# A change to a kernel

A Trainium2 kernel in raw Bass. Each change is traced through the code before it is run; then its result is given, and at the end why.

## The inputs

From the reference program:

~~~python
kernel_name = 'mk_xattn_seq_d1_seqx_r2_d9de99'
~~~

The reference program's inputs, by name, type and shape:

~~~text
x: float32 [16, 512, 1024]
ctx_2048: float32 [16, 512, 1024]
L0_xattn_theta_w: float32 [256, 512]
L0_xattn_theta_b: float32 [256]
L0_xattn_phi_w: float32 [256, 512]
L0_xattn_phi_b: float32 [256]
L0_xattn_g_w: float32 [256, 512]
L0_xattn_g_b: float32 [256]
L0_xattn_w_w: float32 [512, 256]
L0_xattn_w_b: float32 [512]
L0_xattn_bn_gamma: float32 [512]
L0_xattn_bn_beta: float32 [512]
L0_xattn_bn_mean: float32 [512]
L0_xattn_bn_var: float32 [512]
~~~

## The kernel

This version passes the check below.

~~~python
from contextlib import ExitStack
import concourse.bass as bass
from concourse import mybir
F32 = mybir.dt.float32
F32R = mybir.dt.float32r
BF16 = mybir.dt.bfloat16
ALU = mybir.AluOpType
ACT = mybir.ActivationFunctionType
P = 128
EPS = 1e-5
def xattn_kernel(nc, x, ctx_in, theta_w, theta_b, phi_w, phi_b, g_w, g_b, w_w, w_b,
                 bn_gamma, bn_beta, bn_mean, bn_var, out):
    B, C, N = x.shape
    CI = theta_w.shape[0]
    KC = C // P
    KI = CI // P
    HALF = 512
    NH = N // HALF
    CH = N // P
    QT = 4
    QN = N // QT
    NK = C // 32
    RING = 4
    assert CH * 32 == QN and NH * HALF == N
    ROW0 = [sum((KC - r) * P for r in range(i)) for i in range(KC)]
    UPPER = ROW0[-1] + P
    BANK_OF_ROW = [0, 1, 2, 2]
    BANK_SPAN = [(ROW0[0], ROW0[1]), (ROW0[1], ROW0[2]), (ROW0[2], UPPER)]
    LOWER = [(3, 2), (2, 1), (3, 1), (1, 0), (2, 0), (3, 0)]
    T_BANK = [0, 1, 2, 0]
    Q_BANK = [1, 2]
    T_ORDER = [3, 2, 1, 0]
    NW = 5
    SETUP_GROUPS = 10
    G_S, G_LOW, G_TH, G_OUT = 0, 1, 3, 7
    GROUPS = G_OUT + KC * NH
    def seq(b, pos):
        return b * GROUPS + (SETUP_GROUPS + pos)
    with ExitStack() as ctx:
        def sb(name, shape, dt=F32):
            return ctx.enter_context(nc.sbuf_tensor(name, shape, dt))
        def sem(name):
            return ctx.enter_context(nc.semaphore(name))
        x_sb = [sb(f"x_sb{p}", [P, KC, N]) for p in range(2)]
        ctx_sb = sb("ctx_sb", [P, NK, QN])
        ctxT = sb("ctxT", [P, RING, C])
        ctxT_hi = sb("ctxT_hi", [P, CH, C], F32R)
        ctxT_lo = sb("ctxT_lo", [P, CH, C], F32R)
        x_hi = sb("x_hi", [P, KC, N], F32R)
        x_lo = sb("x_lo", [P, KC, N], F32R)
        th_hi = sb("th_hi", [P, KI, N], F32R)
        th_lo = sb("th_lo", [P, KI, N], F32R)
        gram_hi = sb("gram_hi", [P, UPPER], F32R)
        gram_lo = sb("gram_lo", [P, UPPER], F32R)
        low_hi = sb("low_hi", [P, len(LOWER), P], F32R)
        low_lo = sb("low_lo", [P, len(LOWER), P], F32R)
        stage = sb("stage", [P, UPPER])
        t_hi = sb("t_hi", [P, KC, CI], F32R)
        t_lo = sb("t_lo", [P, KC, CI], F32R)
        q_hi = sb("q_hi", [P, KI, C], F32R)
        q_lo = sb("q_lo", [P, KI, C], F32R)
        wt_hi = sb("wt_hi", [P, KC, CI], F32R)
        wt_lo = sb("wt_lo", [P, KC, CI], F32R)
        wp_hi = sb("wp_hi", [P, KC, CI], F32R)
        wp_lo = sb("wp_lo", [P, KC, CI], F32R)
        z_hi = sb("z_hi", [P, KC, C], F32R)
        z_lo = sb("z_lo", [P, KC, C], F32R)
        phi_nat = sb("phi_nat", [P, KI, C])
        zb_row = sb("zb_row", [P, C])
        bp_row = sb("bp_row", [P, CI])
        ctx_sum = sb("ctx_sum", [P, C])
        sum_hi = sb("sum_hi", [P, C], F32R)
        sum_lo = sb("sum_lo", [P, C], F32R)
        ident = sb("ident", [P, P])
        ones_r = sb("ones_r", [P, P], F32R)
        junk = sb("junk", [P, KI, C], BF16)
        s_col = sb("s_col", [P, KC])
        p1_raw = sb("p1_raw", [P, KI])
        p1 = sb("p1", [P, KI])
        vec_rows = sb("vec_rows", [5 * KC + 3 * KI, P])
        vec_cols = sb("vec_cols", [P, 5 * KC + 3 * KI])
        bt_col, bp_col, bg_col = (vec_cols[:, 5 * KC + i * KI:5 * KC + (i + 1) * KI] for i in range(3))
        nbp_col = sb("nbp_col", [P, KI])
        tmp = sb("tmp", [P, 8, KC])
        const = sb("const", [P, KC])
        scale = sb("scale", [P, KC])
        g_nat = x_sb[1][:, 0, :].rearrange("p (k c) -> p k c", k=KI)
        w_nat = x_sb[1][:, 1, :].rearrange("p (m c) -> p m c", m=KC)
        ws_nat = x_sb[1][:, 2, :].rearrange("p (m c) -> p m c", m=KC)
        wsT = x_sb[1][:, 3, :].rearrange("p (k o) -> p k o", k=KI)
        theta_nat = stage[:, 0:KI * C].rearrange("p (k c) -> p k c", k=KI)
        bg_wide = stage[:, KI * C:KI * C + KI * P].rearrange("p (k c) -> p k c", k=KI)
        gbank = [ctx.enter_context(nc.psum_tensor(f"gbank{i}", [P, HALF], F32)) for i in range(3)]
        wbank = [ctx.enter_context(nc.psum_tensor(f"wbank{i}", [P, HALF], F32)) for i in range(NW)]
        def bank(pos):
            return wbank[(SETUP_GROUPS + pos) % NW]
        in_w1, in_w2, in_w3, in_vec, in_bp = (sem(n) for n in ("in_w1", "in_w2", "in_w3", "in_vec", "in_bp"))
        in_w4 = sem("in_w4")
        in_ctx = sem("in_ctx")
        in_x = [sem(f"in_x{p}") for p in range(2)]
        stored = sem("stored")
        ident_done, ones_done = sem("ident_done"), sem("ones_done")
        vec_step = sem("vec_step")
        vec_turned = sem("vec_turned")
        root_done = sem("root_done")
        wide_done = sem("wide_done")
        zb_done, zb_taken = sem("zb_done"), sem("zb_taken")
        split_hi = sem("split_hi")
        ctxT_made = sem("ctxT_made")
        ctxT_hi_made = sem("ctxT_hi_made")
        ctxT_lo_made = sem("ctxT_lo_made")
        ctxT_used = sem("ctxT_used")
        sum_split = sem("sum_split")
        x_hi_made, x_lo_made = sem("x_hi_made"), sem("x_lo_made")
        gram_chunk = sem("gram_chunk")
        gram_row = sem("gram_row")
        gram_f32 = sem("gram_f32")
        gram_hi_made, gram_lo_made = sem("gram_hi_made"), sem("gram_lo_made")
        low_hi_made, low_lo_made = sem("low_hi_made"), sem("low_lo_made")
        s_made = sem("s_made")
        th_hi_made, th_lo_made = sem("th_hi_made"), sem("th_lo_made")
        t_done, t_taken, t_hi_made, t_lo_made = (sem(n) for n in ("t_done", "t_taken", "t_hi_made", "t_lo_made"))
        q_done, q_taken, q_hi_made, q_lo_made = (sem(n) for n in ("q_done", "q_taken", "q_hi_made", "q_lo_made"))
        work_done = sem("work_done")
        work_free = sem("work_free")
        out_made = sem("out_made")
        def f(ap):
            return ap.bitcast(F32)
        def upper(tile, j, i):
            at = ROW0[j] + (i - j) * P
            return tile[:, at:at + P]
        def gram_block(up, low, j, i):
            return upper(up, j, i) if j <= i else low[:, LOWER.index((j, i)), :]
        def batches(eng, body):
            with_pairs = (B - 2) // 2
            with eng.Fori(0, with_pairs) as t:
                body(2 * t, t, 0, True, True)
                body(2 * t + 1, t, 1, True, True)
            body(B - 2, B // 2 - 1, 0, True, False)
            body(B - 1, B // 2 - 1, 1, False, False)
        block = ctx.enter_context(nc.Block())
        @block.sync
        def _(sp):
            def load_ctx(b):
                src = ctx_in[b].rearrange("(k q) (a n) -> a q k n", q=32, a=QT)
                for a in range(QT):
                    sp.dma_start(ctx_sb[32 * a:32 * a + 32, :, :], src[a]).then_inc(in_ctx, 16)
            def load_x(b, par):
                sp.dma_start(x_sb[par][:, :, :], x[b].rearrange("(m p) n -> p m n", p=P)).then_inc(in_x[par], 16)
            sp.dma_start(w_nat, w_w.rearrange("(m p) c -> p m c", p=P)).then_inc(in_w1, 16)
            row = 0
            for v in (w_b, bn_gamma, bn_beta, bn_mean, bn_var, theta_b, phi_b, g_b):
                rows = v.shape[0] // P
                sp.dma_start(vec_rows[row:row + rows, :], v.rearrange("(m p) -> m p", p=P)).then_inc(in_vec, 16)
                row += rows
            sp.dma_start(g_nat, g_w.rearrange("(k p) c -> p k c", p=P)).then_inc(in_w2, 16)
            load_ctx(0)
            sp.dma_start(phi_nat[:, :, :], phi_w.rearrange("(k p) c -> p k c", p=P)).then_inc(in_w3, 16)
            sp.dma_start(theta_nat, theta_w.rearrange("(k p) c -> p k c", p=P)).then_inc(in_w4, 16)
            sp.dma_start(bp_row[:, :], phi_b.partition_broadcast(P)).then_inc(in_bp, 16)
            load_x(0, 0)
            sp.wait_ge(ctxT_made, CH)
            load_ctx(1)
            sp.wait_ge(work_done, SETUP_GROUPS - 4)
            sp.wait_ge(zb_done, 1)
            load_x(1, 1)
            def body(b, half, par, nxt, nxt2):
                if nxt2:
                    sp.wait_ge(ctxT_made, CH * b + 2 * CH)
                    load_ctx(b + 2)
                for m in range(KC):
                    sp.wait_ge(out_made, b * (KC * NH) + NH * (m + 1))
                    sp.dma_start(out[b].rearrange("(m p) n -> m p n", p=P)[m], x_sb[par][:, m, :]).then_inc(stored, 16)
                if nxt2:
                    sp.wait_ge(stored, b * (16 * KC) + 16 * KC)
                    load_x(b + 2, par)
            batches(sp, body)
            sp.wait_ge(stored, 16 * KC * B)
        @block.gpsimd
        def _(pool):
            nc.gpsimd.memset(ident[:, :], 0.0).then_inc(ident_done, 1)
            pool.wait_ge(ident_done, 1)
            nc.gpsimd.affine_select(out=ident[:, :], in_=ident[:, :], compare_op=ALU.not_equal, fill=1.0, base=0,
                                    pattern=[[-1, P]], channel_multiplier=1).then_inc(ident_done, 1)
            nc.gpsimd.memset(ones_r[:, :].bitcast(F32), 1.0).then_inc(ones_done, 1)
            def prep_ctx(b):
                for c in range(CH):
                    src = ctxT[:, c % RING, :]
                    pool.wait_ge(ctxT_hi_made, CH * b + (c + 1))
                    nc.gpsimd.tensor_tensor(ctxT_lo[:, c, :], src, f(ctxT_hi[:, c, :]),
                                            ALU.subtract).then_inc(ctxT_lo_made, 1)
                    if c == 0:
                        nc.gpsimd.tensor_copy(ctx_sum[:, :], src).then_inc(ctxT_used, 1)
                    else:
                        pool.wait_ge(ctxT_used, CH * b + c)
                        if c == CH - 1:
                            nc.gpsimd.tensor_tensor(sum_hi[:, :], ctx_sum[:, :], src, ALU.add).then_inc(sum_split, 1)
                        nc.gpsimd.tensor_tensor(ctx_sum[:, :], ctx_sum[:, :], src, ALU.add).then_inc(ctxT_used, 1)
                pool.wait_ge(ctxT_used, CH * b + CH)
                pool.wait_ge(sum_split, 2 * b + 1)
                nc.gpsimd.tensor_tensor(sum_lo[:, :], ctx_sum[:, :], f(sum_hi[:, :]), ALU.subtract).then_inc(sum_split, 1)
            def prep_x(b, par):
                for k in range(KC):
                    pool.wait_ge(x_hi_made, KC * b + (k + 1))
                    nc.gpsimd.tensor_tensor(x_lo[:, k, :], x_sb[par][:, k, :], f(x_hi[:, k, :]),
                                            ALU.subtract).then_inc(x_lo_made, 1)
            prep_ctx(0)
            prep_x(0, 0)
            def body(b, half, par, nxt, nxt2):
                if nxt:
                    prep_ctx(b + 1)
                    prep_x(b + 1, 1 - par)
            batches(pool, body)
        @block.scalar
        def _(act):
            def hi(dst, src, sem_):
                nc.scalar.activation(dst, src, ACT.Copy).then_inc(sem_, 1)
            def ctx_hi(b, c):
                act.wait_ge(ctxT_made, CH * b + (c + 1))
                hi(ctxT_hi[:, c, :], ctxT[:, c % RING, :], ctxT_hi_made)
            def prep_x(b, half, par):
                act.wait_ge(in_x[par], 16 * half + 16)
                for k in range(KC):
                    hi(x_hi[:, k, :], x_sb[par][:, k, :], x_hi_made)
            act.wait_ge(vec_step, 2)
            nc.scalar.activation(tmp[:, 1, :], tmp[:, 0, :], ACT.Sqrt).then_inc(root_done, 1)
            for c in range(CH):
                ctx_hi(0, c)
            for g in range(KC):
                act.wait_ge(work_done, 3 + g)
                hi(z_hi[:, g, :], wbank[(2 + g) % NW][:, :], split_hi)
            for g, dst in ((6, wp_hi[:, 0:2, :]), (7, wp_hi[:, 2:4, :]), (8, wt_hi[:, 0:2, :]), (9, wt_hi[:, 2:4, :])):
                act.wait_ge(work_done, g + 1)
                hi(dst, wbank[g % NW][:, :].rearrange("p (k c) -> p k c", k=2), split_hi)
            prep_x(0, 0, 0)
            def body(b, half, par, nxt, nxt2):
                if nxt:
                    for c in range(CH - 1):
                        act.wait_ge(gram_chunk, (CH - 1) * b + (c + 1))
                        ctx_hi(b + 1, c)
                for i, (a, z) in enumerate(BANK_SPAN):
                    act.wait_ge(gram_row, 3 * b + (i + 1))
                    hi(stage[:, a:z], gbank[i][:, 0:z - a], gram_f32)
                if nxt:
                    ctx_hi(b + 1, CH - 1)
                for g in range(2):
                    act.wait_ge(work_done, seq(b, G_LOW + g + 1))
                    hi(low_hi[:, 3 * g:3 * g + 3, :],
                       bank(G_LOW + g)[:, 0:3 * P].rearrange("p (j c) -> p j c", j=3), low_hi_made)
                def theta(m):
                    for h in range(NH):
                        act.wait_ge(work_done, seq(b, G_TH + NH * m + h + 1))
                        nc.scalar.activation(th_hi[:, m, h * HALF:(h + 1) * HALF], bank(G_TH + NH * m + h)[:, :],
                                             ACT.Identity, bias=bt_col[:, m:m + 1]).then_inc(th_hi_made, 1)
                theta(0)
                for r, m in enumerate(T_ORDER):
                    act.wait_ge(t_taken, KC * b + (r + 1))
                    hi(t_hi[:, m, :], stage[:, r * CI:(r + 1) * CI], t_hi_made)
                for k in range(KI):
                    act.wait_ge(q_taken, KI * b + (k + 1))
                    hi(q_hi[:, k, :], stage[:, k * C:(k + 1) * C], q_hi_made)
                theta(1)
                if nxt:
                    prep_x(b + 1, half + (1 if par else 0), 1 - par)
            batches(act, body)
        @block.vector
        def _(dve):
            steps = [0]
            def chain(ins):
                steps[0] += 1
                ins.then_inc(vec_step, 1)
                dve.wait_ge(vec_step, steps[0])
            def transpose_chunk(b, c, free):
                if free:
                    dve.wait_ge(ctxT_used, CH * b + (c + 1 - RING))
                nc.vector.transpose(ctxT[:, c % RING, :].rearrange("p (k q) -> p k q", q=32),
                                    ctx_sb[:, :, 32 * c:32 * c + 32]).then_inc(ctxT_made, 1)
            dve.wait_ge(vec_turned, 1)
            chain(nc.vector.tensor_copy(vec_cols[:, :], gbank[1][:, 0:5 * KC + 3 * KI]))
            wb_, gamma_, beta_, mean_, var_ = (vec_cols[:, i * KC:(i + 1) * KC] for i in range(5))
            ve, root, r0, r2, r3, r4, wm = (tmp[:, i, :] for i in range(7))
            chain(nc.vector.tensor_scalar(ve, var_, EPS, None, ALU.add))
            dve.wait_ge(root_done, 1)
            chain(nc.vector.reciprocal(r0, root))
            chain(nc.vector.tensor_tensor(r2, r0, r0, ALU.mult))
            chain(nc.vector.tensor_tensor(r3, r2, ve, ALU.mult))
            chain(nc.vector.tensor_scalar(r4, r3, -0.5, 1.5, ALU.mult, ALU.add))
            chain(nc.vector.tensor_tensor(r2, r0, r4, ALU.mult))
            chain(nc.vector.tensor_tensor(scale[:, :], r2, gamma_, ALU.mult))
            chain(nc.vector.tensor_tensor(wm, wb_, mean_, ALU.subtract))
            chain(nc.vector.tensor_tensor(r3, wm, scale[:, :], ALU.mult))
            chain(nc.vector.tensor_tensor(const[:, :], r3, beta_, ALU.add))
            nc.vector.tensor_scalar(nbp_col[:, :], bp_col[:, :], float(N), None, ALU.mult).then_inc(wide_done, 1)
            dve.wait_ge(in_w1, 16)
            for m in range(KC):
                nc.vector.tensor_scalar(ws_nat[:, m, :], w_nat[:, m, :], scale[:, m:m + 1], 1.0 / N,
                                        ALU.mult, ALU.mult).then_inc(wide_done, 1)
            dve.wait_ge(ones_done, 1)
            for k in range(KI):
                nc.vector.tensor_scalar(bg_wide[:, k, :], f(ones_r[:, :]), bg_col[:, k:k + 1], None,
                                        ALU.mult).then_inc(wide_done, 1)
            for k in range(KI):
                dve.wait_ge(work_done, k + 1)
                nc.vector.tensor_copy(wsT[:, k, :], wbank[k][:, :]).then_inc(work_free, 1)
            dve.wait_ge(in_ctx, 16 * QT)
            for c in range(CH):
                transpose_chunk(0, c, c >= RING)
            for g in range(KC):
                dve.wait_ge(split_hi, g + 1)
                nc.vector.tensor_tensor(z_lo[:, g, :], wbank[(2 + g) % NW][:, :], f(z_hi[:, g, :]),
                                        ALU.subtract).then_inc(work_free, 1)
            dve.wait_ge(zb_done, 1)
            nc.vector.tensor_copy(zb_row[:, :], gbank[0][:, :]).then_inc(zb_taken, 1)
            for g, dh, dl in ((6, wp_hi[:, 0:2, :], wp_lo[:, 0:2, :]), (7, wp_hi[:, 2:4, :], wp_lo[:, 2:4, :]),
                              (8, wt_hi[:, 0:2, :], wt_lo[:, 0:2, :]), (9, wt_hi[:, 2:4, :], wt_lo[:, 2:4, :])):
                dve.wait_ge(split_hi, g - 1)
                nc.vector.tensor_tensor(dl, wbank[g % NW][:, :].rearrange("p (k c) -> p k c", k=2), f(dh),
                                        ALU.subtract).then_inc(work_free, 1)
            dve.wait_ge(in_bp, 16)
            def body(b, half, par, nxt, nxt2):
                dve.wait_ge(work_done, seq(b, G_S + 1))
                s_all = bank(G_S)
                for i in range(KC):
                    nc.vector.tensor_tensor_reduce(junk[:, 0, i * P:(i + 1) * P], s_all[:, i * P:(i + 1) * P], ident[:, :], 1.0, 0.0,
                                                   ALU.mult, ALU.add, s_col[:, i:i + 1]).then_inc(s_made, 1)
                for k in range(KI):
                    if k == 1:
                        dve.wait_ge(s_made, 7 * b + KC)
                    ins = nc.vector.tensor_tensor_reduce(junk[:, 1 - k, :], s_all[:, :], phi_nat[:, k, :], 1.0, 0.0,
                                                         ALU.mult, ALU.add, p1_raw[:, k:k + 1])
                    ins.then_inc(s_made, 1)
                dve.wait_ge(s_made, 7 * b + 6)
                nc.vector.tensor_tensor(p1[:, :], p1_raw[:, :], nbp_col[:, :], ALU.add).then_inc(s_made, 1)
                dve.wait_ge(s_made, 7 * b + 7)
                dve.sem_inc(work_free, 1)
                if nxt:
                    dve.wait_ge(in_ctx, b * (16 * QT) + 32 * QT)
                    for c in range(CH):
                        transpose_chunk(b + 1, c, True)
                for i, (a, z) in enumerate(BANK_SPAN):
                    dve.wait_ge(gram_f32, 3 * b + (i + 1))
                    nc.vector.tensor_copy(gram_hi[:, a:z], stage[:, a:z]).then_inc(gram_hi_made, 1)
                    dve.wait_ge(gram_hi_made, 3 * b + (i + 1))
                    nc.vector.tensor_tensor(gram_lo[:, a:z], stage[:, a:z], f(gram_hi[:, a:z]),
                                            ALU.subtract).then_inc(gram_lo_made, 1)
                for g in range(2):
                    dve.wait_ge(low_hi_made, 2 * b + (g + 1))
                    nc.vector.tensor_tensor(low_lo[:, 3 * g:3 * g + 3, :],
                                            bank(G_LOW + g)[:, 0:3 * P].rearrange("p (j c) -> p j c", j=3),
                                            f(low_hi[:, 3 * g:3 * g + 3, :]),
                                            ALU.subtract).then_inc(low_lo_made, 1)
                    dve.wait_ge(low_lo_made, 2 * b + (g + 1))
                    dve.sem_inc(work_free, 1)
                def theta(m):
                    for h in range(NH):
                        dve.wait_ge(th_hi_made, KI * NH * b + (NH * m + h + 1))
                        cols = slice(h * HALF, (h + 1) * HALF)
                        nc.vector.scalar_tensor_tensor(out=th_lo[:, m, cols], in0=bank(G_TH + NH * m + h)[:, :],
                                                       scalar=bt_col[:, m:m + 1], in1=f(th_hi[:, m, cols]),
                                                       op0=ALU.add, op1=ALU.subtract).then_inc(th_lo_made, 1)
                theta(0)
                def t_lo_part(r):
                    m = T_ORDER[r]
                    dve.wait_ge(t_hi_made, KC * b + (r + 1))
                    nc.vector.tensor_tensor(t_lo[:, m, :], stage[:, r * CI:(r + 1) * CI], f(t_hi[:, m, :]),
                                            ALU.subtract).then_inc(t_lo_made, 1)
                for r, m in enumerate(T_ORDER):
                    dve.wait_ge(t_done, KC * b + (r + 1))
                    nc.vector.scalar_tensor_tensor(out=stage[:, r * CI:(r + 1) * CI], in0=bp_row[:, :],
                                                   scalar=s_col[:, m:m + 1],
                                                   in1=gbank[T_BANK[r]][:, 0:CI],
                                                   op0=ALU.mult, op1=ALU.add).then_inc(t_taken, 1)
                    if r > 0:
                        t_lo_part(r - 1)
                t_lo_part(KC - 1)
                def q_lo_part(k):
                    dve.wait_ge(q_hi_made, KI * b + (k + 1))
                    nc.vector.tensor_tensor(q_lo[:, k, :], stage[:, k * C:(k + 1) * C], f(q_hi[:, k, :]),
                                            ALU.subtract).then_inc(q_lo_made, 1)
                for k in range(KI):
                    dve.wait_ge(q_done, KI * b + (k + 1))
                    nc.vector.scalar_tensor_tensor(out=stage[:, k * C:(k + 1) * C], in0=zb_row[:, :],
                                                   scalar=p1[:, k:k + 1], in1=gbank[Q_BANK[k]][:, :],
                                                   op0=ALU.mult, op1=ALU.add).then_inc(q_taken, 1)
                    if k > 0:
                        q_lo_part(k - 1)
                q_lo_part(KI - 1)
                theta(1)
                dve.wait_ge(th_lo_made, KI * NH * b + KI * NH)
                dve.sem_inc(work_free, KI * NH)
                for m in range(KC):
                    for h in range(NH):
                        pos = G_OUT + NH * m + h
                        cols = slice(h * HALF, (h + 1) * HALF)
                        dve.wait_ge(work_done, seq(b, pos + 1))
                        nc.vector.scalar_tensor_tensor(out=x_sb[par][:, m, cols], in0=bank(pos)[:, :],
                                                       scalar=const[:, m:m + 1], in1=x_sb[par][:, m, cols],
                                                       op0=ALU.add, op1=ALU.add).then_inc(out_made, 1)
                        dve.wait_ge(out_made, b * (KC * NH) + (NH * m + h + 1))
                        dve.sem_inc(work_free, 1)
            batches(dve, body)
        @block.tensor
        def _(pe):
            def mm(dst, lhsT, rhs, start, stop):
                return nc.tensor.matmul(dst, lhsT, rhs, start=start, stop=stop, skip_group_check=True)
            def setup():
                pe.wait_ge(ident_done, 2)
                pe.wait_ge(in_vec, 16 * 8)
                rows = 5 * KC + 3 * KI
                nc.tensor.transpose(gbank[1][:, 0:rows], vec_rows[:, :], ident[0:rows, 0:rows]).then_inc(vec_turned, 1)
                pe.wait_ge(wide_done, 1 + KC)
                for k in range(KI):
                    for m in range(KC):
                        ins = nc.tensor.transpose(wbank[k][:, m * P:(m + 1) * P], ws_nat[:, m, k * P:(k + 1) * P],
                                                  ident[:, :])
                    ins.then_inc(work_done, 1)
                pe.wait_ge(in_w2, 16)
                pe.wait_ge(work_free, KI)
                for j in range(KC):
                    for k in range(KI):
                        ins = nc.tensor.matmul(wbank[(2 + j) % NW][:, :], g_nat[:, k, j * P:(j + 1) * P], wsT[:, k, :],
                                               start=k == 0, stop=k == KI - 1)
                    ins.then_inc(work_done, 1)
                pe.wait_ge(wide_done, 1 + KC + KI)
                for k in range(KI):
                    ins = nc.tensor.matmul(gbank[0][:, :], bg_wide[:, k, :], wsT[:, k, :], start=k == 0,
                                           stop=k == KI - 1)
                ins.then_inc(zb_done, 1)
                for name, nat, first in ((in_w3, phi_nat, 6), (in_w4, theta_nat, 8)):
                    pe.wait_ge(name, 16)
                    for g in range(2):
                        pe.wait_ge(work_free, first + g - NW + 1)
                        for j in range(2):
                            for k in range(KI):
                                c = 2 * g + j
                                ins = nc.tensor.transpose(
                                    wbank[(first + g) % NW][:, j * CI + k * P:j * CI + (k + 1) * P],
                                    nat[:, k, c * P:(c + 1) * P], ident[:, :])
                        ins.then_inc(work_done, 1)
            setup()
            pe.wait_ge(zb_taken, 1)
            def body(b, half, par, nxt, nxt2):
                def own(pos):
                    pe.wait_ge(work_free, seq(b, pos - NW + 1))
                own(G_S)
                pe.wait_ge(sum_split, 2 * b + 2)
                mm(bank(G_S)[:, :], ones_r[:, :], sum_hi[:, :], True, False)
                mm(bank(G_S)[:, :], ones_r[:, :], sum_lo[:, :], False, True).then_inc(work_done, 1)
                for c in range(CH):
                    pe.wait_ge(ctxT_lo_made, CH * b + (c + 1))
                    for i in range(KC):
                        base = 0 if i < 3 else ROW0[3] - ROW0[2]
                        dst = gbank[BANK_OF_ROW[i]][:, base:base + C - i * P]
                        h_i = ctxT_hi[:, c, i * P:(i + 1) * P]
                        l_i = ctxT_lo[:, c, i * P:(i + 1) * P]
                        mm(dst, h_i, ctxT_hi[:, c, i * P:], c == 0 and i < 3, False)
                        mm(dst, h_i, ctxT_lo[:, c, i * P:], False, False)
                        ins = mm(dst, l_i, ctxT_hi[:, c, i * P:], False, c == CH - 1)
                        if c == CH - 1 and i != 2:
                            ins.then_inc(gram_row, 1)
                    if c < CH - 1:
                        ins.then_inc(gram_chunk, 1)
                def theta(m, ks):
                    for k in ks:
                        if k == 0:
                            for h in range(NH):
                                own(G_TH + NH * m + h)
                        if m == 0:
                            pe.wait_ge(x_lo_made, KC * b + (k + 1))
                        w_h, w_l = wt_hi[:, k, m * P:(m + 1) * P], wt_lo[:, k, m * P:(m + 1) * P]
                        for w, src in ((w_h, x_hi), (w_h, x_lo), (w_l, x_hi)):
                            for h in range(NH):
                                last = k == KC - 1 and w is w_l
                                ins = mm(bank(G_TH + NH * m + h)[:, :], w, src[:, k, h * HALF:(h + 1) * HALF],
                                         k == 0 and src is x_hi and w is w_h, last)
                                if last:
                                    ins.then_inc(work_done, 1)
                def t_block(r):
                    m = T_ORDER[r]
                    dst = gbank[T_BANK[r]][:, 0:CI]
                    for j in range(KC):
                        g_h, g_l = gram_block(gram_hi, low_hi, j, m), gram_block(gram_lo, low_lo, j, m)
                        mm(dst, g_h, wp_hi[:, j, :], j == 0, False)
                        mm(dst, g_h, wp_lo[:, j, :], False, False)
                        ins = mm(dst, g_l, wp_hi[:, j, :], False, j == KC - 1)
                    ins.then_inc(t_done, 1)
                theta(0, (0, 1))
                pe.wait_ge(gram_f32, 3 * b + 3)
                for g in range(2):
                    own(G_LOW + g)
                    for n in range(3):
                        j, i = LOWER[3 * g + n]
                        ins = nc.tensor.transpose(bank(G_LOW + g)[:, n * P:(n + 1) * P], upper(stage, i, j), ident[:, :])
                    ins.then_inc(work_done, 1)
                theta(0, (2, 3))
                pe.wait_ge(gram_lo_made, 3 * b + 3)
                t_block(0)
                pe.wait_ge(low_lo_made, 2 * b + 1)
                t_block(1)
                t_block(2)
                pe.wait_ge(low_lo_made, 2 * b + 2)
                pe.wait_ge(t_taken, KC * b + 1)
                t_block(3)
                theta(1, (0, 1))
                pe.wait_ge(t_taken, KC * b + 3)
                for r, j in enumerate(T_ORDER):
                    pe.wait_ge(t_lo_made, KC * b + (r + 1))
                    for k in range(KI):
                        dst = gbank[Q_BANK[k]][:, :]
                        t_h, t_l = t_hi[:, j, k * P:(k + 1) * P], t_lo[:, j, k * P:(k + 1) * P]
                        mm(dst, t_h, z_hi[:, j, :], r == 0, False)
                        mm(dst, t_h, z_lo[:, j, :], False, False)
                        ins = mm(dst, t_l, z_hi[:, j, :], False, r == KC - 1)
                        if r == KC - 1:
                            ins.then_inc(q_done, 1)
                theta(1, (2, 3))
                def out_part(m, k):
                    if k == 0:
                        for h in range(NH):
                            own(G_OUT + NH * m + h)
                    q_h, q_l = q_hi[:, k, m * P:(m + 1) * P], q_lo[:, k, m * P:(m + 1) * P]
                    for w, src in ((q_h, th_hi), (q_h, th_lo), (q_l, th_hi)):
                        for h in range(NH):
                            last = k == KI - 1 and w is q_l
                            ins = mm(bank(G_OUT + NH * m + h)[:, :], w, src[:, k, h * HALF:(h + 1) * HALF],
                                     k == 0 and src is th_hi and w is q_h, last)
                            if last:
                                ins.then_inc(work_done, 1)
                pe.wait_ge(q_lo_made, KI * b + 1)
                out_part(0, 0)
                out_part(1, 0)
                pe.wait_ge(q_lo_made, KI * b + 2)
                pe.wait_ge(th_lo_made, KI * NH * b + KI * NH)
                out_part(0, 1)
                out_part(1, 1)
                for m in (2, 3):
                    out_part(m, 0)
                    out_part(m, 1)
            batches(pe, body)
_INS = ['x', 'ctx_2048', 'L0_xattn_theta_w', 'L0_xattn_theta_b', 'L0_xattn_phi_w', 'L0_xattn_phi_b',
        'L0_xattn_g_w', 'L0_xattn_g_b', 'L0_xattn_w_w', 'L0_xattn_w_b', 'L0_xattn_bn_gamma',
        'L0_xattn_bn_beta', 'L0_xattn_bn_mean', 'L0_xattn_bn_var']
_OUT = ((16, 512, 1024), 'float32')
def kernel(**inputs):
    import numpy as _np
    import concourse.bacc as _bacc
    from concourse import mybir as _mybir
    from concourse.bass_utils import run_bass_kernel_spmd as _run
    nc = _bacc.Bacc("TRN2", target_bir_lowering=False, num_devices=1, dynamic_dma_scratch_size=1024)
    arrays, args = {}, []
    for name in _INS:
        a = _np.ascontiguousarray(inputs[name])
        arrays[f"in_{name}_dram"] = a
        args.append(nc.dram_tensor(f"in_{name}_dram", a.shape, _mybir.dt.from_np(a.dtype), kind="ExternalInput").ap())
    shape, dtype = _OUT
    args.append(nc.dram_tensor("out_0_dram", shape, _mybir.dt.from_np(_np.dtype(dtype)), kind="ExternalOutput").ap())
    xattn_kernel(nc, *args)
    r = _run(nc, [arrays], core_ids=[0])
    return r.results[0]["out_0_dram"]
~~~

## The check

Each version is built for the chip and then run in the instruction-level simulator with its race detector on. The run must end, and the outputs must be finite and agree with the reference within bounds. A version can fail by a data race, a semaphore race, a deadlock, NaN or inf, wrong values, a read of memory that it has not written, or a refusal by the build. The simulator fills memory that was never written with NaN and refuses most reads of bytes that still belong to an earlier tile.

## Change 1, to the kernel above

~~~diff
--- before.py
+++ after.py
@@ -21,6 +21,7 @@
     QN = N // QT
     NK = C // 32
     RING = 4
+    EARLY = 6
     assert CH * 32 == QN and NH * HALF == N
     ROW0 = [sum((KC - r) * P for r in range(i)) for i in range(KC)]
     UPPER = ROW0[-1] + P
@@ -116,14 +117,13 @@
         gram_row = sem("gram_row")
         gram_f32 = sem("gram_f32")
         gram_hi_made, gram_lo_made = sem("gram_hi_made"), sem("gram_lo_made")
-        low_hi_made, low_lo_made = sem("low_hi_made"), sem("low_lo_made")
+        low_hi_made = sem("low_hi_made")
         s_made = sem("s_made")
-        th_hi_made, th_lo_made = sem("th_hi_made"), sem("th_lo_made")
+        th_hi_made = sem("th_hi_made")
         t_done, t_taken, t_hi_made, t_lo_made = (sem(n) for n in ("t_done", "t_taken", "t_hi_made", "t_lo_made"))
         q_done, q_taken, q_hi_made, q_lo_made = (sem(n) for n in ("q_done", "q_taken", "q_hi_made", "q_lo_made"))
         work_done = sem("work_done")
         work_free = sem("work_free")
-        out_made = sem("out_made")
         def f(ap):
             return ap.bitcast(F32)
         def upper(tile, j, i):
@@ -169,7 +169,7 @@
                     sp.wait_ge(ctxT_made, CH * b + 2 * CH)
                     load_ctx(b + 2)
                 for m in range(KC):
-                    sp.wait_ge(out_made, b * (KC * NH) + NH * (m + 1))
+                    sp.wait_ge(work_free, seq(b, G_OUT + NH * (m + 1)))
                     sp.dma_start(out[b].rearrange("(m p) n -> m p n", p=P)[m], x_sb[par][:, m, :]).then_inc(stored, 16)
                 if nxt2:
                     sp.wait_ge(stored, b * (16 * KC) + 16 * KC)
@@ -183,12 +183,17 @@
             nc.gpsimd.affine_select(out=ident[:, :], in_=ident[:, :], compare_op=ALU.not_equal, fill=1.0, base=0,
                                     pattern=[[-1, P]], channel_multiplier=1).then_inc(ident_done, 1)
             nc.gpsimd.memset(ones_r[:, :].bitcast(F32), 1.0).then_inc(ones_done, 1)
-            def prep_ctx(b):
+            def prep_ctx(b, first=False):
                 for c in range(CH):
                     src = ctxT[:, c % RING, :]
-                    pool.wait_ge(ctxT_hi_made, CH * b + (c + 1))
-                    nc.gpsimd.tensor_tensor(ctxT_lo[:, c, :], src, f(ctxT_hi[:, c, :]),
-                                            ALU.subtract).then_inc(ctxT_lo_made, 1)
+                    if first:
+                        pool.wait_ge(ctxT_made, c + 1)
+                    else:
+                        if c == 0:
+                            pool.wait_ge(sum_split, 2 * b)
+                        pool.wait_ge(ctxT_hi_made, CH * b + (c + 1))
+                        nc.gpsimd.tensor_tensor(ctxT_lo[:, c, :], src, f(ctxT_hi[:, c, :]),
+                                                ALU.subtract).then_inc(ctxT_lo_made, 1)
                     if c == 0:
                         nc.gpsimd.tensor_copy(ctx_sum[:, :], src).then_inc(ctxT_used, 1)
                     else:
@@ -204,7 +209,7 @@
                     pool.wait_ge(x_hi_made, KC * b + (k + 1))
                     nc.gpsimd.tensor_tensor(x_lo[:, k, :], x_sb[par][:, k, :], f(x_hi[:, k, :]),
                                             ALU.subtract).then_inc(x_lo_made, 1)
-            prep_ctx(0)
+            prep_ctx(0, first=True)
             prep_x(0, 0)
             def body(b, half, par, nxt, nxt2):
                 if nxt:
@@ -235,14 +240,12 @@
             prep_x(0, 0, 0)
             def body(b, half, par, nxt, nxt2):
                 if nxt:
-                    for c in range(CH - 1):
+                    for c in range(EARLY):
                         act.wait_ge(gram_chunk, (CH - 1) * b + (c + 1))
                         ctx_hi(b + 1, c)
                 for i, (a, z) in enumerate(BANK_SPAN):
                     act.wait_ge(gram_row, 3 * b + (i + 1))
                     hi(stage[:, a:z], gbank[i][:, 0:z - a], gram_f32)
-                if nxt:
-                    ctx_hi(b + 1, CH - 1)
                 for g in range(2):
                     act.wait_ge(work_done, seq(b, G_LOW + g + 1))
                     hi(low_hi[:, 3 * g:3 * g + 3, :],
@@ -253,6 +256,9 @@
                         nc.scalar.activation(th_hi[:, m, h * HALF:(h + 1) * HALF], bank(G_TH + NH * m + h)[:, :],
                                              ACT.Identity, bias=bt_col[:, m:m + 1]).then_inc(th_hi_made, 1)
                 theta(0)
+                if nxt:
+                    for c in range(EARLY, CH):
+                        ctx_hi(b + 1, c)
                 for r, m in enumerate(T_ORDER):
                     act.wait_ge(t_taken, KC * b + (r + 1))
                     hi(t_hi[:, m, :], stage[:, r * CI:(r + 1) * CI], t_hi_made)
@@ -303,8 +309,15 @@
                 dve.wait_ge(work_done, k + 1)
                 nc.vector.tensor_copy(wsT[:, k, :], wbank[k][:, :]).then_inc(work_free, 1)
             dve.wait_ge(in_ctx, 16 * QT)
+            def first_lo(c):
+                dve.wait_ge(ctxT_hi_made, c + 1)
+                nc.vector.tensor_tensor(ctxT_lo[:, c, :], ctxT[:, c % RING, :], f(ctxT_hi[:, c, :]),
+                                        ALU.subtract).then_inc(ctxT_lo_made, 1)
             for c in range(CH):
                 transpose_chunk(0, c, c >= RING)
+                if c > 0:
+                    first_lo(c - 1)
+            first_lo(CH - 1)
             for g in range(KC):
                 dve.wait_ge(split_hi, g + 1)
                 nc.vector.tensor_tensor(z_lo[:, g, :], wbank[(2 + g) % NW][:, :], f(z_hi[:, g, :]),
@@ -318,6 +331,10 @@
                                         ALU.subtract).then_inc(work_free, 1)
             dve.wait_ge(in_bp, 16)
             def body(b, half, par, nxt, nxt2):
+                if nxt:
+                    dve.wait_ge(in_ctx, b * (16 * QT) + 32 * QT)
+                    for c in range(EARLY):
+                        transpose_chunk(b + 1, c, True)
                 dve.wait_ge(work_done, seq(b, G_S + 1))
                 s_all = bank(G_S)
                 for i in range(KC):
@@ -325,18 +342,12 @@
                                                    ALU.mult, ALU.add, s_col[:, i:i + 1]).then_inc(s_made, 1)
                 for k in range(KI):
                     if k == 1:
-                        dve.wait_ge(s_made, 7 * b + KC)
+                        dve.wait_ge(s_made, 6 * b + KC)
                     ins = nc.vector.tensor_tensor_reduce(junk[:, 1 - k, :], s_all[:, :], phi_nat[:, k, :], 1.0, 0.0,
                                                          ALU.mult, ALU.add, p1_raw[:, k:k + 1])
                     ins.then_inc(s_made, 1)
-                dve.wait_ge(s_made, 7 * b + 6)
-                nc.vector.tensor_tensor(p1[:, :], p1_raw[:, :], nbp_col[:, :], ALU.add).then_inc(s_made, 1)
-                dve.wait_ge(s_made, 7 * b + 7)
-                dve.sem_inc(work_free, 1)
-                if nxt:
-                    dve.wait_ge(in_ctx, b * (16 * QT) + 32 * QT)
-                    for c in range(CH):
-                        transpose_chunk(b + 1, c, True)
+                dve.wait_ge(s_made, 6 * b + 6)
+                nc.vector.tensor_tensor(p1[:, :], p1_raw[:, :], nbp_col[:, :], ALU.add).then_inc(work_free, 1)
                 for i, (a, z) in enumerate(BANK_SPAN):
                     dve.wait_ge(gram_f32, 3 * b + (i + 1))
                     nc.vector.tensor_copy(gram_hi[:, a:z], stage[:, a:z]).then_inc(gram_hi_made, 1)
@@ -348,17 +359,18 @@
                     nc.vector.tensor_tensor(low_lo[:, 3 * g:3 * g + 3, :],
                                             bank(G_LOW + g)[:, 0:3 * P].rearrange("p (j c) -> p j c", j=3),
                                             f(low_hi[:, 3 * g:3 * g + 3, :]),
-                                            ALU.subtract).then_inc(low_lo_made, 1)
-                    dve.wait_ge(low_lo_made, 2 * b + (g + 1))
-                    dve.sem_inc(work_free, 1)
+                                            ALU.subtract).then_inc(work_free, 1)
                 def theta(m):
                     for h in range(NH):
                         dve.wait_ge(th_hi_made, KI * NH * b + (NH * m + h + 1))
                         cols = slice(h * HALF, (h + 1) * HALF)
                         nc.vector.scalar_tensor_tensor(out=th_lo[:, m, cols], in0=bank(G_TH + NH * m + h)[:, :],
                                                        scalar=bt_col[:, m:m + 1], in1=f(th_hi[:, m, cols]),
-                                                       op0=ALU.add, op1=ALU.subtract).then_inc(th_lo_made, 1)
+                                                       op0=ALU.add, op1=ALU.subtract).then_inc(work_free, 1)
                 theta(0)
+                if nxt:
+                    for c in range(EARLY, CH):
+                        transpose_chunk(b + 1, c, True)
                 def t_lo_part(r):
                     m = T_ORDER[r]
                     dve.wait_ge(t_hi_made, KC * b + (r + 1))
@@ -377,6 +389,7 @@
                     dve.wait_ge(q_hi_made, KI * b + (k + 1))
                     nc.vector.tensor_tensor(q_lo[:, k, :], stage[:, k * C:(k + 1) * C], f(q_hi[:, k, :]),
                                             ALU.subtract).then_inc(q_lo_made, 1)
+                dve.wait_ge(work_free, seq(b, G_S + 1))
                 for k in range(KI):
                     dve.wait_ge(q_done, KI * b + (k + 1))
                     nc.vector.scalar_tensor_tensor(out=stage[:, k * C:(k + 1) * C], in0=zb_row[:, :],
@@ -386,8 +399,6 @@
                         q_lo_part(k - 1)
                 q_lo_part(KI - 1)
                 theta(1)
-                dve.wait_ge(th_lo_made, KI * NH * b + KI * NH)
-                dve.sem_inc(work_free, KI * NH)
                 for m in range(KC):
                     for h in range(NH):
                         pos = G_OUT + NH * m + h
@@ -395,9 +406,7 @@
                         dve.wait_ge(work_done, seq(b, pos + 1))
                         nc.vector.scalar_tensor_tensor(out=x_sb[par][:, m, cols], in0=bank(pos)[:, :],
                                                        scalar=const[:, m:m + 1], in1=x_sb[par][:, m, cols],
-                                                       op0=ALU.add, op1=ALU.add).then_inc(out_made, 1)
-                        dve.wait_ge(out_made, b * (KC * NH) + (NH * m + h + 1))
-                        dve.sem_inc(work_free, 1)
+                                                       op0=ALU.add, op1=ALU.add).then_inc(work_free, 1)
             batches(dve, body)
         @block.tensor
         def _(pe):
@@ -442,10 +451,6 @@
             def body(b, half, par, nxt, nxt2):
                 def own(pos):
                     pe.wait_ge(work_free, seq(b, pos - NW + 1))
-                own(G_S)
-                pe.wait_ge(sum_split, 2 * b + 2)
-                mm(bank(G_S)[:, :], ones_r[:, :], sum_hi[:, :], True, False)
-                mm(bank(G_S)[:, :], ones_r[:, :], sum_lo[:, :], False, True).then_inc(work_done, 1)
                 for c in range(CH):
                     pe.wait_ge(ctxT_lo_made, CH * b + (c + 1))
                     for i in range(KC):
@@ -460,6 +465,11 @@
                             ins.then_inc(gram_row, 1)
                     if c < CH - 1:
                         ins.then_inc(gram_chunk, 1)
+                    if c == CH - 3:
+                        own(G_S)
+                        pe.wait_ge(sum_split, 2 * b + 2)
+                        mm(bank(G_S)[:, :], ones_r[:, :], sum_hi[:, :], True, False)
+                        mm(bank(G_S)[:, :], ones_r[:, :], sum_lo[:, :], False, True).then_inc(work_done, 1)
                 def theta(m, ks):
                     for k in ks:
                         if k == 0:
@@ -495,10 +505,10 @@
                 theta(0, (2, 3))
                 pe.wait_ge(gram_lo_made, 3 * b + 3)
                 t_block(0)
-                pe.wait_ge(low_lo_made, 2 * b + 1)
+                pe.wait_ge(work_free, seq(b, G_LOW + 1))
                 t_block(1)
                 t_block(2)
-                pe.wait_ge(low_lo_made, 2 * b + 2)
+                pe.wait_ge(work_free, seq(b, G_LOW + 2))
                 pe.wait_ge(t_taken, KC * b + 1)
                 t_block(3)
                 theta(1, (0, 1))
@@ -530,7 +540,7 @@
                 out_part(0, 0)
                 out_part(1, 0)
                 pe.wait_ge(q_lo_made, KI * b + 2)
-                pe.wait_ge(th_lo_made, KI * NH * b + KI * NH)
+                pe.wait_ge(work_free, seq(b, G_TH + KI * NH))
                 out_part(0, 1)
                 out_part(1, 1)
                 for m in (2, 3):
~~~

### Trace

1. Hunks in order.
- `EARLY = 6`.
- Semaphores `low_lo_made`, `th_lo_made`, `out_made` are removed.
- The SP store wait moves to `work_free`.
- Pool `prep_ctx` gets `first`: batch 0 waits on `ctxT_made` and skips `ctxT_lo`; later batches wait on `sum_split` at c=0.
- The pool call becomes `first=True`.
- ACT: `ctx_hi` for chunks 0..5 early, chunks 6 and 7 after `theta(0)`.
- DVE setup: `first_lo` writes `ctxT_lo` from ring `ctxT`.
- DVE body: transposes 0..5 at the top; `s_made` counts 6 per batch; `p1`, `low_lo`, `th_lo` and the output adds increment `work_free` directly; transposes 6 and 7 after `theta(0)`; a wait before the `p1` read.
- PE: the G_S matmuls move into the gram loop at c=5; three waits move to `work_free`.

Numbers: C=512, N=1024, KC=4, CH=8, NH=2, RING=4. KI=2 follows from `G_OUT - G_TH = 4 = KI*NH`. GROUPS=15, `seq(b,pos)=15b+10+pos`.

2. `work_free` count. Setup gives 2+4+4=10. Per batch, in DVE order: `p1` (pos 0), two `low_lo` (1,2), `theta(0)` (3,4), `theta(1)` (5,6), eight outputs (7..14), 15 in all. The Trainium skill, PSUM — Partial Sum Buffer, states that the VectorE queue is strict FIFO and that increments attached to an engine instruction fire on completion. All increments come from VectorE, so each value names one instruction.
- SP: b=0, m=0 waits for 19, which is output (0,1); m=3 waits for 25, the last output.
- PE: `seq(b,2)`=12 is `low_lo` g=0, 13 is g=1, and `seq(b,7)`=17 is the last `th_lo`.
- `own(G_OUT)` needs `seq(b,3)`, `own(G_OUT+3)` needs `seq(b,6)`, the first `th_lo` of `theta(1)`; PE has already issued `theta(1,(2,3))`, so no cycle forms.
- `own(G_S)` needs `seq(b,-4)`, and the bank of G_S is released by `p1`, which follows `s_made >= 6b+6`. The four plus two reduces give 6 per batch.
- `p1` is read after `dve.wait_ge(work_free, seq(b, G_S + 1))`.

The counts agree.

3. Setup ring, batch 0. DVE order: T0, T1, lo0, T2, lo1, T3, lo2, T4, lo3, T5, and so on to T7, lo6, lo7. Tc writes slot c%4. Readers of a slot are now ACT (`hi`), pool (sum) and DVE (`first_lo`).

Does T4 (slot 0) wait for ACT's read of chunk 0? It waits for `ctxT_used >= 1`, which in `first` mode no longer implies `ctxT_hi_made`. But `first_lo(0)` ran `dve.wait_ge(ctxT_hi_made, 1)` earlier on the same queue, which closes ACT's read. The pool's `ctx_sum` read is closed by `ctxT_used`. At c=7 the `sum_hi` add has no later writer of slot 3 until batch 1, whose T3 waits for `ctxT_used >= 8`, raised by the following pool add, as before the change.

4. `first_lo` itself. Its read of `ctxT` follows Tc through `ctxT_made`, ACT, `ctxT_hi_made`, so the read-after-write is ordered. Its operands are SBUF, start at partition 0, and have the dtypes the pool version had.

The write-after-read is different. lo0 reads slot 0 and increments only `ctxT_lo_made`. T4 overwrites slot 0. T4's waits are `ctxT_used >= 1`, raised by the pool's copy, which in `first` mode waits only on `ctxT_made >= 1`, and the earlier `ctxT_hi_made` waits. No DVE wait on `ctxT_lo_made` exists anywhere, and neither ACT nor pool waits on it. PE does, but no PE signal reaches T4 through it: PE's first `ctxT_lo_made` wait follows `zb_taken`, which DVE raises after this loop. So no semaphore chain leads from lo0 to T4, and likewise lo1 to T5, lo2 to T6, lo3 to T7. Only program order on VectorE joins them: lo0, T2, lo1, T3, lo2, T4.

5. Is program order enough? The Trainium skill, VectorE: DVE Perf Modes, says the drain between DVE ops is a start gap and not a visibility fence, and that a same-engine read-after-write needs a semaphore or one intervening op. This case is a write after a read with four ops between, in a FIFO queue, so on the chip lo0 has long consumed its input. How the race detector treats it, the Trainium skill does not say.

The kernel gives evidence on both sides. It guards a same-engine write-after-write on `junk` (`dve.wait_ge(s_made, ... + KC)`), and this change adds `pool.wait_ge(sum_split, 2 * b)`, a same-engine write-after-read guard: `sum_lo` reads `ctx_sum`, then the c=0 copy overwrites it. Those pairs are nearly adjacent. The unguarded pair here is a real gap in the semaphore graph, met in every run. One detail narrows it: T4 is preceded by `ctxT_hi_made >= 3`, ACT chunk 2, after `ctxT_made >= 3`, which is T2's completion. T2 is issued after lo0 on the FIFO queue. So DVE has observed the completion of a VectorE instruction later than lo0 before issuing T4. In general Tc follows `ctxT_hi_made >= c-1`, hence T(c-2) complete, which comes after lo(c-4). This corrects step 4: with in-order completion on VectorE the chain exists, and the gap closes.

6. Batch 1, T0 writes slot 0, last read by lo4, with T6 after it and observed through lo6's wait. T2 and T3 overwrite slots read by lo6 and lo7; the later `dve.wait_ge(split_hi, g - 1)` up to 8 follows PE groups that waited on `work_free` from `z_lo` ops issued after lo7. Ordered.

7. Deadlock, body b=0. DVE T4 of batch 1 needs `ctxT_used >= 9`: pool chunk 0, which needs ACT `ctx_hi(1,0)`, which needs `gram_chunk >= 1` and ACT's `prep_x(0)`. Pool first needs `prep_x(0,0)`, fed by ACT only. PE's chunk 0 needs `ctxT_lo_made >= 1` from setup. T5 needs `gram_chunk >= 2`. None depends on the DVE body. G_S at c=5 needs `sum_split >= 2` (setup) and `work_free >= 6`. ACT's early chunk 5 needs T5 and `gram_chunk >= 6`, both reachable. T6 and T7 need `ctxT_used >= 11, 12`, from early chunks. ACT's chunks 6 and 7 come before `t_hi`, and DVE issues T6, T7 before `t_taken`. For b=7, T0 of batch 8 needs `ctxT_used >= 61` and `in_ctx`, loaded after `ctxT_made >= 64`, both from the previous body. For b=15 `nxt` is false. No cycle.

8. Moved G_S read of `sum_hi`/`sum_lo`. Could pool overwrite them for b+1 first? The write sits at c=7, after `ctxT_hi_made` for chunk 7, which ACT now issues after `gram_row >= 3b+3`; those matmuls follow the G_S matmuls, and MATMULs complete in program order per the Trainium skill, TensorE: Matmul & The Clock Gate. The same `gram_row` wait protects `ctxT_hi[:, 6:8]`, whose `gram_chunk` wait was dropped for chunk 6, and `ctxT_lo` follows through `ctxT_hi_made`. G_S uses `wbank[0]`, separate from the open `gbank` groups, so its `start` clears no gram bits. `s_col` and `p1` of b+1 follow `work_done` from PE, after batch b's output matmuls, which follow `q_lo_made`.

9. Weighing. Counts match, no cycle appears, and nothing unwritten is read. The riskiest new access is T4..T7 overwriting slots read by `first_lo`, closed by `dve.wait_ge(ctxT_hi_made, c + 1)` through a later transpose's completion; a data race report there is the residual risk. The forecast is a pass.

Verdict before the run: it passes the check (chance of passing: 74 in 100).

### Result

The version passed the check.

## Why change 1 passed

A near version failed with a data race:

~~~text
RaceCondition: Single-core race (core 0)
WRITE(ctx_sum) without proper synchronization with prior op READ(ctx_sum) which is Pool instruction #18, but this WRITE is only synchronized with Pool instructions through #17.
Prior Instruction I-274 :  PL TensorTensor wait:S[sum_split]>=1 out=[dt.float32r@sum_lo_set:[[512, 128], [1, 512]]] in=[dt.float32@ctx_sum_set:[[512, 128], [1, 512]], dt.float32@sum_hi_set:[[512, 128], [1, 512]]] op=AluOpType.subtract  update:S[sum_split]++1
Current Instruction I-298 :  PL TensorCopy out=[dt.float32@ctx_sum_set:[[512, 128], [1, 512]]] in=[dt.float32@ctxT_set:[[2048, 128], [1, 512]]]  update:S[ctxT_used]++1
~~~

From that version to this one:

~~~diff
--- before.py
+++ after.py
@@ -190,4 +190,6 @@
                         pool.wait_ge(ctxT_made, c + 1)
                     else:
+                        if c == 0:
+                            pool.wait_ge(sum_split, 2 * b)
                         pool.wait_ge(ctxT_hi_made, CH * b + (c + 1))
                         nc.gpsimd.tensor_tensor(ctxT_lo[:, c, :], src, f(ctxT_hi[:, c, :]),
~~~

The weak place is `ctx_sum` on Pool. The `sum_lo` subtract of batch b-1 reads it, and `tensor_copy(ctx_sum[:, :], src)` at c=0 of batch b overwrites it. The near version's message names this pair: I-274 writes `sum_lo` from `ctx_sum`, and I-298 copies into `ctx_sum`.

Both lines stand in the original kernel, where a chain ordered them. PE ran `pe.wait_ge(sum_split, 2 * b + 2)` before its gram loop, ACT's `ctx_hi(b + 1, 0)` waited on `gram_chunk`, and Pool waited on `ctxT_hi_made`. The change moves that PE wait under `if c == CH - 3`, so the first `gram_chunk` increment no longer implies it. The DVE transposes also moved ahead of the `work_done` wait that implied it.

The last Pool instruction still observed is likely the final `ctx_sum` add, through `pool.wait_ge(ctxT_used, CH * b + CH)`, which fits "through #17" against #18.

`pool.wait_ge(sum_split, 2 * b)` restores the order. Each batch increments `sum_split` twice, `sum_lo` second, so 2 at b=1 is the completion of I-274.

The rule comes from the message, which shows it for this pair on Pool: the write must be tied by a wait or an explicit drain to the earlier read on its own engine, and program order alone does not count. Whether the near version would harm a chip is not run.

The trace in hindsight. Step 5 decided it: the chain through `ctxT_hi_made` orders the reads of lo0 to lo3 before T4 to T7, the transposes that reuse their slots, and the pass shows that the detector reported no race on those pairs. The message answers step 5's doubt for Pool only: this same-engine write after a read is reported there. No run here shows such a report on VectorE. Step 5 named the `sum_split` guard but not why it became necessary.

False steps:
- Step 4, "no semaphore chain leads from lo0 to T4": T2's completion gives one, as step 5 corrected. Step 5's own "a real gap in the semaphore graph" is false for the same reason.
- Step 5, "Those pairs are nearly adjacent": five Pool instructions lie between the `sum_lo` subtract and the copy, four from `prep_x` and one `ctxT_lo` subtract.
- Step 7, "None depends on the DVE body": `ctx_hi(1, 0)` waits for `ctxT_made >= 9`, the body's T0, issued before T4.

To carry over. When a wait moves later in one engine's stream, list the pairs on other engines that were ordered only by a chain through it, including a read and a later overwrite on one engine. Each such pair needs a semaphore path from the read's completion to the write or, on one engine, an explicit drain between them.
